# Causal multi-head attention, residual layer norm and quantised linear layer

A Trainium2 kernel in raw Bass for eight cores, and a series of changes to it. Each change is traced through the code, then its result is given.

Each core handles two sequences of 2048 rows in eight chunks of 512 query rows. For every pair of heads the tensor engine writes scores to PSUM banks 0 to 3, the scalar engine writes their exponentials to `PT`, GpSimd masks the diagonal blocks, and a second set of matmuls accumulates P·V in banks 4 and 5, which the vector engine normalises and a transposing DMA puts into `QO`. Between these, `Filler` objects run the projections, the output product, and the quantised layer in banks 6 and 7, with layer norms and quantisation of each 128-row tile in `Z` on the vector, scalar and GpSimd engines. The builder appends closures to one list per engine, guided by a model clock `st["now"]`. Order between engines comes only from semaphores: `bump` returns a token for an increment already emitted, and `wait` puts a `wait_ge` for it in front of the consumer.

## The inputs

The reference program's inputs, by name, type and shape, before any split over the cores:

~~~text
L0_attn_x: float32 [16, 2048, 1024]
L0_attn_WQ: float32 [1024, 1024]
L0_attn_WK: float32 [1024, 1024]
L0_attn_WV: float32 [1024, 1024]
L0_attn_WO: float32 [1024, 1024]
L0_ffn_w_int8: int32 [1024, 1024]
L0_ffn_weight_scale: float32 []
L0_ffn_bias: float32 [1024]
~~~

## The kernel

This version passes the check below. Parts that the changes do not touch are left out, as marked.

~~~python
import numpy as np
from contextlib import ExitStack
import concourse.bass as bass
import concourse.mybir as mybir
from concourse.bass_utils import run_bass_kernel_spmd
F32 = mybir.dt.float32
F16 = mybir.dt.float16
BF16 = mybir.dt.bfloat16
I32 = mybir.dt.int32
AF = mybir.ActivationFunctionType
ALU = mybir.AluOpType
AX = mybir.AxisListType
NCORE = 8
BPC = 2
S = 2048
D = 1024
EXP_SHIFT = -15.0
RNE = 1536.0
NCH = 8
NZ = 4
VS = 66
BASE = 16512
SIZES = (("wq", 16384), ("wk", 16384), ("wv", 16384), ("wo", 16384),
# ... lines 24 to 27 left out
OFF = {}
# ... lines 29 to 33 left out
class Filler:
    def __init__(self, name, ns, ready, pieces, done):
        self.name = name
        self.ns = ns
        self.ready = ready
        self.pieces = pieces
        self.done = done
def build_nc():
    nc = bass.Bass("TRN2", target_bir_lowering=False)
    x_h = nc.dram_tensor("x", [BPC, S, D], F32, kind="ExternalInput")
    xt_h = nc.dram_tensor("xt", [BPC, D, S], F32, kind="ExternalInput")
    wq_h = nc.dram_tensor("wqt", [D, D], F32, kind="ExternalInput")
    wk_h = nc.dram_tensor("wkt", [D, D], F32, kind="ExternalInput")
    wv_h = nc.dram_tensor("wvt", [D, D], F32, kind="ExternalInput")
    wo_h = nc.dram_tensor("wot", [D, D], F32, kind="ExternalInput")
    w8_h = nc.dram_tensor("w8t", [D, D], I32, kind="ExternalInput")
    ws_h = nc.dram_tensor("wsc", [1, 1], F32, kind="ExternalInput")
    bias_h = nc.dram_tensor("bias", [1, D], F32, kind="ExternalInput")
    y_h = nc.dram_tensor("y", [BPC, S, D], F32, kind="ExternalOutput")
    with ExitStack() as ctx:
        e = ctx.enter_context
        def at(name, shape, dtype, key, skip=0):
            return nc.alloc_sbuf_tensor_at(name, shape, dtype,
                                           offset=OFF[key] + skip)
        WQ = at("WQ", [128, 8192], BF16, "wq")
        WK = at("WK", [128, 8192], BF16, "wk")
        WV = at("WV", [128, 8192], BF16, "wv")
        WO = at("WO", [128, 8192], BF16, "wo")
        W8 = at("W8", [128, 8192], BF16, "w8")
        KT = at("KT", [128, 16384], BF16, "kt")
        VX = at("VX", [128, 16 * 16 * VS], BF16, "vx")
        XT0 = at("XT0", [128, 4096], BF16, "vx", 12 * 16 * VS * 2)
        XT1 = at("XT1", [128, 4096], BF16, "xt")
        QO = at("QO", [128, 8192], BF16, "qo")
        PT = at("PT", [128, 4096], BF16, "pt")
        OS = at("OS", [128, 1024], BF16, "os")
        Z = at("Z", [128, NZ * 1024], F32, "z")
        Q16 = at("Q16", [128, 1024], F16, "q16")
        QB = at("QB", [128, 1024], BF16, "q16")
        O6 = at("O6", [128, 1024], BF16, "q16")
        QT8 = at("QT8", [128, 2048], BF16, "qt8")
        BIAS = at("BIAS", [128, 1024], F32, "bias")
        MASK = at("MASK", [128, 128], BF16, "mask")
        IOT = at("IOT", [128, 128], I32, "iot")
        SM = at("SM", [128, 256], F32, "sm")
        EB = SM[:, 160:161]
        WS127 = SM[:, 161:162]
        WSB = SM[:, 162:163]
        NHALF = SM[:, 164:166]
        RINV = SM[:, 168:184]
        ps = e(nc.psum_tensor("ps", [128, 4096], F32))
        sem = {k: e(nc.semaphore("sem_" + k)) for k in
               ("t", "v", "s", "m", "x0a", "x0b", "xt", "xv", "wo", "w8", "cb", "bi")}
        for j in range(4):
            sem["wk%d" % j] = e(nc.semaphore("sem_wk%d" % j))
            sem["wq%d" % j] = e(nc.semaphore("sem_wq%d" % j))
        for j in range(2):
            sem["wv%d" % j] = e(nc.semaphore("sem_wv%d" % j))
        for j in range(8):
            sem["ot%d" % j] = e(nc.semaphore("sem_ot%d" % j))
        sem["tr"] = e(nc.semaphore("sem_tr"))
        for j in range(NZ):
            sem["xl%d" % j] = e(nc.semaphore("sem_xl%d" % j))
            sem["ys%d" % j] = e(nc.semaphore("sem_ys%d" % j))
# ... lines 98 to 101 left out
        def emit(engine, fn):
            ops[engine].append(fn)
        def bump(key, n=1):
            count[key] += n
            return (key, count[key])
        def wait(engine, *toks):
            for key, val in toks:
                if known[engine].get(key, 0) >= val:
                    continue
                known[engine][key] = val
                emit(engine, lambda eng, s=sem[key], val=val:
                     eng.wait_ge(s, val))
        def ap(t, off, *dims):
            return bass.AP(t, off, [list(d) for d in dims])
        def wslice(w_h, W, c0, c1, key):
            def f(eng):
                src = ap(w_h, c0, (D, 128), (128 * D, 8), (1, c1 - c0))
                dst = ap(W, c0, (8192, 128), (1024, 8), (1, c1 - c0))
                eng.dma_start(dst, src).then_inc(sem[key], 16)
            emit("g", f)
            return bump(key, 16)
        def xt_load(dst_t, g, k0, k1, key):
            b, qc = g // 4, g % 4
            def f(eng):
                src = ap(xt_h, b * D * S + k0 * 128 * S + qc * 512,
                         (S, 128), (128 * S, k1 - k0), (1, 512))
                dst = ap(dst_t, k0 * 512, (4096, 128), (512, k1 - k0),
                         (1, 512))
                eng.dma_start(dst, src).then_inc(sem[key], 16)
            emit("g", f)
            return bump(key, 16)
# ... lines 133 to 150 left out
        def f(eng):
            eng.iota(IOT[:, :], [[1, 128]],
                     channel_multiplier=-1).then_inc(sem["m"], 1)
        emit("g", f)
        tok_iota = bump("m")
        def f(eng):
            eng.dma_start(WSB, ap(ws_h, 0, (0, 128), (1, 1))
                          ).then_inc(sem["cb"], 16)
        emit("y", f)
        tok_cb = bump("cb", 16)
        def f(eng):
            eng.memset(EB, EXP_SHIFT)
            eng.memset(NHALF, -0.5)
            eng.memset(ap(VX, 64, (256 * VS, 128), (VS, 12 * 16), (1, 1)),
                       1.0).then_inc(sem["v"], 1)
# ... lines 166 to 168 left out
        def f(eng):
            eng.tensor_single_scalar(MASK[:, :], IOT[:, :], 0.0, ALU.is_ge)
            eng.tensor_scalar(WS127, WSB, 1.0 / 127.0, None,
                              ALU.mult).then_inc(sem["v"], 1)
        consts_fn = f
        ops["v"], vhead = [], ops["v"]
# ... lines 175 to 177 left out
        bg = []
        def later(ns, fn):
            timed.append((st["now"] + ns, len(timed), fn))
        def spend(ns):
            st["now"] += ns
            while True:
                due = [x for x in timed if x[0] <= st["now"]]
                if not due:
                    break
                x = min(due)
                timed.remove(x)
                x[2]()
            while (bg and st["now"] >= st["hold"]
                   and (st["dve"] <= st["now"] or len(bg) > 12)):
                cost, fn = bg.pop(0)
                dve_load(cost)
                fn()
        def dve_load(ns):
            st["dve"] = max(st["dve"], st["now"] - 800.0) + ns
        bank_free = {0: (), 1: ()}
        bank_time = {0: -1.0, 1: -1.0}
        main = []
        def bank_of(n):
            return ps[:, 3072 + n * 512:3072 + n * 512 + 512]
        def take(lst):
            for k, fl in enumerate(lst):
                if fl.ready():
                    return lst.pop(k)
            return None
        def open_bank(fl):
            held = st["open"][1] if st["open"] is not None else None
            n = min((k for k in (0, 1) if k != held),
                    key=lambda k: bank_time[k])
            wait("t", *bank_free[n])
            return [fl, n, list(fl.pieces(n))]
        def issue(cur):
            fl, n, pieces = cur
            ns, fn = pieces.pop(0)
            fn()
            st["now"] += ns
            if not pieces:
                bank_free[n] = (fl.done(n),)
                bank_time[n] = st["now"]
                if cur is st["open"]:
                    st["open"] = None
            spend(0.0)
            return ns
        def step():
            if st["open"] is None:
                fl = take(main)
                if fl is None:
                    return 0.0
                st["open"] = open_bank(fl)
            return issue(st["open"])
        def fill(budget):
            st["debt"] += budget
            while st["debt"] > 200.0:
                ns = step()
                if ns == 0.0:
                    st["debt"] = 0.0
                    break
                st["debt"] -= ns
        def left():
            n = sum(fl.ns for fl in main)
            if st["open"] is not None:
                n += sum(p[0] for p in st["open"][2])
            return n
# ... lines 245 to 255 left out
        def eight(n, lhs, rhs, toks):
            out = bank_of(n)
            def piece(p):
                def go():
                    if p == 0:
                        wait("t", *toks())
                    def f(eng):
                        for kk in (2 * p, 2 * p + 1):
                            mm = eng.matmul(out, lhs(kk), rhs(kk),
                                            start=(kk == 0), stop=(kk == 7),
                                            skip_group_check=True)
                        if p == 3:
                            mm.then_inc(sem["t"], 1)
                    emit("t", f)
                    if p == 3:
                        bump("t")
                return go
            return [(432.0, piece(p)) for p in range(4)]
        def t_tok():
            return ("t", count["t"])
        def evac_engine(g):
# ... lines 277 to 285 left out
            return "v"
        def copy_out(engine, dst, src, key):
            if engine == "s":
                emit("s", lambda eng: eng.copy(dst, src).then_inc(
# ... lines 290 to 298 left out
        def xt_of(g):
            return XT0 if g in in_v else XT1
        def proj_filler(which, g, i):
            W = WQ if which == "q" else WK
            X = xt_of(g)
            def pieces(n):
                return eight(
                    n,
                    lambda kk: W[:, kk * 1024 + i * 128:
                                 kk * 1024 + i * 128 + 128],
                    lambda kk: X[:, kk * 512:kk * 512 + 512],
                    lambda: (tok_w[which, i // 2],) + tok_xt[g])
# ... lines 311 to 326 left out
            def ready():
                if g not in xt_there:
                    return False
                if which == "q" and g >= 2:
                    return wo_left.get(g - 2, 8) == 0
                if which == "k" and g == 4:
                    return state["s_done"].get(3, -1) >= i
                return True
            return Filler((which, g, i), 1728.0, ready, pieces, done)
        def v_filler(g, r, dc):
            X = xt_of(g)
            def pieces(n):
                return eight(
                    n,
                    lambda kk: X[:, kk * 512 + r * 128:
                                 kk * 512 + r * 128 + 128],
                    lambda kk: WV[:, kk * 1024 + dc * 512:
                                  kk * 1024 + dc * 512 + 512],
                    lambda: (tok_w["v", dc],) + tok_xt[g])
# ... lines 346 to 360 left out
            def ready():
                if g not in xt_there:
                    return False
                if g == 4:
                    return state["o_done"].get(3, -1) >= dc * 4 + 3
                return True
# ... lines 367 to 369 left out
        def next_xt(g, t):
            if g in (2, 5):
# ... lines 372 to 375 left out
                tok_ones[g // 4] = bump("v")
            nxt = {0: 2, 1: 3, 3: 4, 4: 6, 6: 7}.get(g)
            if nxt is not None:
                wait("g", t)
                tok_xt[nxt] = (xt_load(xt_of(nxt), nxt, 0, 8,
                                       "xv" if nxt in in_v else "xt"),)
                later(12000.0, lambda: xt_there.add(nxt))
        tok_ones = {}
        def xt5_load(t):
            wait("g", t)
            tok_xt[5] = (xt_load(XT0, 5, 0, 8, "xv"),)
            later(12000.0, lambda: xt_there.add(5))
        subs = [(g, 0, 4) for g in range(NCH - 1)]
        subs += [(NCH - 1, 0, 2), (NCH - 1, 2, 1), (NCH - 1, 3, 1)]
        units = []
        for su, (g, q0, nq) in enumerate(subs):
            first_k = 4 * (g % 4) + q0
            for hp in range(8):
                if nq == 4:
                    kinds = ["d0", "d1", "d2"] + list(range(first_k))
                elif nq == 2:
                    kinds = ["e"] + list(range(0, first_k, 2))
                else:
                    kinds = ["f"] + list(range(first_k % 4, first_k, 4))
                for kd in kinds:
                    units.append((su, hp, kd))
        tok_exp, tok_pv, tok_mask = {}, {}, {}
        tok_oe, tok_ot = {}, {}
        def s_matmuls(u):
            su, hp, kd = units[u]
            g, q0, nq = subs[su]
            k0 = 4 * (g % 4) + q0
            if nq == 1:
                keys = ([k0] + list(range(k0 % 4)) if kd == "f"
                        else list(range(kd, kd + 4)))
                return [(k, j * 128, q0 * 128, 128)
                        for j, k in enumerate(keys)]
            if nq == 2:
                if kd == "e":
                    return [(k0, 0, q0 * 128, 256),
                            (k0 + 1, 256, q0 * 128 + 128, 128)]
                return [(kd, 0, q0 * 128, 256), (kd + 1, 256, q0 * 128, 256)]
            if kd == "d0":
                return [(k0, 0, 0, 512)]
            if kd == "d1":
                return [(k0 + 1, 128, 128, 384), (k0 + 3, 0, 384, 128)]
            if kd == "d2":
                return [(k0 + 2, 256, 256, 256)]
            return [(kd, 0, 0, 512)]
        def emit_s(u):
            su, hp, kd = units[u]
# ... lines 427 to 435 left out
            if u >= 2:
                wait("t", tok_exp[u - 2])
            else:
                wait("t", tok_const)
            sl = (g * 8 + hp) % 16
            def f(eng):
                for k, c0, q0, n in mm:
                    for s_ in range(2):
                        p0 = 64 * s_
                        last = eng.matmul(
                            ps[:, (u % 2) * 1024 + s_ * 512 + c0:
                               (u % 2) * 1024 + s_ * 512 + c0 + n],
                            KT[p0:p0 + 64, hp * 2048 + k * 128:
                               hp * 2048 + k * 128 + 128],
                            QO[p0:p0 + 64, sl * 512 + q0:
                               sl * 512 + q0 + n],
                            start=True, stop=True, skip_group_check=True)
                last.then_inc(sem["t"], 1)
            emit("t", f)
            tok = bump("t")
            if u + 1 == len(units) or units[u + 1][1] != hp:
                state["s_done"][su] = hp
            wait("s", tok)
            if u >= 4:
                wait("s", tok_pv[u - 4])
            elif u == 0:
                wait("s", tok_const)
            pt0 = (u % 4) * 1024
            s0 = (u % 2) * 1024
            if kd in ("d2", "e", "f"):
                c0, nc_ = {"d2": (256, 256), "e": (0, 384),
                           "f": (0, 128 * len(mm))}[kd]
                dst = ap(PT, pt0 + c0, (4096, 128), (512, 2), (1, nc_))
                src = ap(ps, s0 + c0, (4096, 128), (512, 2), (1, nc_))
            else:
                dst = PT[:, pt0:pt0 + 1024]
                src = ps[:, s0:s0 + 1024]
            emit("s", lambda eng: eng.activation(
                dst, src, AF.Exp, bias=EB, scale=0.125
            ).then_inc(sem["s"], 1))
            tok_exp[u] = bump("s")
            cols = sum(n for _, _, _, n in mm)
            exp_end[u] = (max(exp_end.get(u - 1, 0.0), st["now"] + 600.0)
                          + 60.0 + 1.97 * cols)
            if kd in ("d0", "d1", "d2", "e", "f"):
                wait("g", tok_exp[u], tok_consts2[0])
                m0, step_, nb = {"d0": (0, 128, 1), "d1": (0, 128, 2),
                                 "d2": (256, 128, 1), "e": (0, 256, 2),
                                 "f": (0, 128, 1)}[kd]
                blk = ap(PT, pt0 + m0, (4096, 128), (512, 2), (step_, nb),
                         (1, 128))
                msk = ap(MASK, 0, (128, 128), (0, 2), (0, nb), (1, 128))
                emit("g", lambda eng: eng.tensor_tensor(
                    blk, blk, msk, ALU.mult).then_inc(sem["m"], 1))
                tok_mask[u] = bump("m")
            spend(100.0 + 216.0)
        def pv_lists(u):
            su, hp, kd = units[u]
            g, q0, nq = subs[su]
            k0 = 4 * (g % 4) + q0
            if kd == "e":
                return [(k0, 1, 128)], [(k0, 0, 0), (k0 + 1, 1, 256)]
            if nq == 1:
                if kd == "f":
                    return ([(k, 0, 128 + k * 128) for k in range(k0 % 4)],
                            [(k0, 0, 0)])
                return [(kd + j, 0, j * 128) for j in range(4)], []
            if nq == 2:
                return [(kd + j, q, j * 256 + q * 128)
                        for j in range(2) for q in range(2)], []
            if kd == "d0":
                return [(k0, q, q * 128) for q in (1, 2, 3)], [(k0, 0, 0)]
            if kd == "d1":
                return ([(k0 + 1, 2, 256), (k0 + 1, 3, 384)],
                        [(k0 + 1, 1, 128), (k0 + 3, 3, 0)])
            if kd == "d2":
                return [(k0 + 2, 3, 384)], [(k0 + 2, 2, 256)]
            return [(kd, q, q * 128) for q in range(4)], []
        pv_count = {}
        exp_end = {}
        def o_place(su, hp):
            nq = subs[su][2]
            if nq == 4:
                return 2048, 512, False
            return 2048 + ((su * 8 + hp) % 2) * 512, nq * 65, True
        def emit_pv(u, items, last_of_unit):
            su, hp, kd = units[u]
            g, q0, nq = subs[su]
            b = g // 4
            if not items:
                return
            n0 = pv_count.get((su, hp), 0)
            pv_count[su, hp] = n0 + len(items)
            first_k = 4 * (g % 4) + q0
            total = first_k * nq + nq * (nq + 1) // 2
            i = su * 8 + hp
            if n0 == 0 and i:
                back = 2 if nq < 4 and subs[(i - 2) // 8][2] < 4 else 1
                wait("t", tok_oe[(i - back) // 8, (i - back) % 8])
            o_at, o_head, one = o_place(su, hp)
            wait("t", tok_exp[u])
            for k, _, _ in items:
                key = (b * 4 + k // 4, k % 4, hp // 4)
                force(("v",) + key)
                wait("t", tok_v[key])
                if k >= 12:
                    wait("t", tok_ones[b])
            pt0 = (u % 4) * 1024
            items = list(items)
            def f(eng):
                for j, (k, q, c0) in enumerate(items):
                    for s_ in range(2):
                        h = hp * 2 + s_
                        last = eng.matmul(
                            ps[:, o_at + s_ * o_head + q * 65:
                               o_at + s_ * o_head + q * 65 + 65],
                            PT[:, pt0 + s_ * 512 + c0:
                               pt0 + s_ * 512 + c0 + 128],
                            VX[:, (k * 16 + h) * VS:(k * 16 + h) * VS + 65],
                            start=(n0 + j == 0 and not (one and s_)),
                            stop=(n0 + j == total - 1
                                  and not (one and not s_)),
                            skip_group_check=True)
                last.then_inc(sem["t"], 1)
            emit("t", f)
            tok = bump("t")
            if last_of_unit:
                tok_pv[u] = tok
            if pv_count[su, hp] == total:
                st["hold"] = 0.0
                o_out(su, hp)
            elif total - pv_count[su, hp] <= 4:
                st["hold"] = st["now"] + 2000.0
            spend(60.0 * len(items))
        def o_out(su, hp):
            g, q0, nq = subs[su]
            i = su * 8 + hp
            state["o_done"][su] = hp
# ... lines 574 to 577 left out
            if su:
                wait("v", tok_ot[(i - 2) // 8, (i - 2) % 8])
            out, o_row, o0 = OS, 1024, (i % 2) * 512
            if su == 0 and i >= 2:
                out, o_row, o0 = ((O6, 1024, (i - 2) * 512) if i < 4 else
                                  (QT8, 2048, (i - 4) * 512))
            r0 = 168 + (i % 2) * 8
            o_at, o_head, _ = o_place(su, hp)
            def f(eng):
                eng.reciprocal(ap(SM, r0, (256, 128), (4, 2), (1, nq)),
                               ap(ps, o_at + 64, (4096, 128), (o_head, 2),
                                  (65, nq)))
                eng.drain()
                eng.tensor_tensor(
                    ap(out, o0, (o_row, 128), (64, 2), (128, nq), (1, 64)),
                    ap(ps, o_at, (4096, 128), (o_head, 2), (65, nq), (1, 64)),
                    ap(SM, r0, (256, 128), (4, 2), (1, nq), (0, 64)),
                    ALU.mult).then_inc(sem["v"], 1)
            emit("v", f)
            dve_load(350.0 + 160.0 * nq)
            tok_oe[su, hp] = bump("v")
            wait("y", tok_oe[su, hp])
            c0 = ((g * 8 + hp) % 16) * 512 + q0 * 128
            key = "ot%d" % (i % 2 if i >= 8 else i)
            emit("y", lambda eng: eng.dma_start_transpose(
                ap(QO, c0, (8192, 128), (128, nq), (1, 128)),
                out[:, o0:o0 + nq * 128]).then_inc(sem[key], 16))
            tok_ot[su, hp] = bump(key, 16)
            if hp == 7:
                later(5500.0 if su < len(subs) - 1 else 3800.0, lambda: state["ot_all"].add(su))
        tok_x, tok_store, tok_sm, tok_q16, tok_qt8 = {}, {}, {}, {}, {}
        tok_sm2, tok_out = {}, {}
        tflag = {"qt8": set(), "resid": set()}
        wo_left = {}
        def zt(n, c0=0, c1=1024):
            z0 = (n % NZ) * 1024
            return Z[:, z0 + c0:z0 + c1]
        def sm(n, c0, c1):
            s0 = (n % 4) * 40
            return SM[:, s0 + c0:s0 + c1]
        def rows(t_h, n, c0=0, c1=D):
            g, r = n // 4, n % 4
            return ap(t_h, (g // 4) * S * D + ((g % 4) * 512 + r * 128) * D
                      + c0, (D, 128), (1, c1 - c0))
        def x_load(n):
            if n >= 4 * NCH:
                return
            if n >= NZ:
                wait("y", tok_store[n - NZ])
            key = "xl%d" % (n % NZ)
            emit("y", lambda eng: eng.dma_start(
                zt(n), rows(x_h, n)).then_inc(sem[key], 16))
            tok_x[n] = bump(key, 16)
        def wo_filler(n, dc):
            g, r = n // 4, n % 4
            su = g if g < NCH - 1 else g + max(0, r - 1)
            def pieces(m):
                return eight(
                    m,
                    lambda kk: QO[:, ((g * 8 + kk) % 16) * 512 + r * 128:
                                  ((g * 8 + kk) % 16) * 512 + r * 128 + 128],
                    lambda kk: WO[:, kk * 1024 + dc * 512:
                                  kk * 1024 + dc * 512 + 512],
                    lambda: (tok_w["o"],) + tuple(tok_ot[su, h]
                                                  for h in range(8)))
            def done(m):
                wo_left[g] = wo_left.get(g, 8) - 1
                wait("v", t_tok(), tok_x[n])
                dve_load(750.0)
                z = zt(n, dc * 512, dc * 512 + 512)
                emit("v", lambda eng: eng.scalar_tensor_tensor(
                    z, bank_of(m), 1.0, z, ALU.mult, ALU.add
                ).then_inc(sem["v"], 1))
                tok = bump("v")
                z_half(n, dc)
                if dc == 1:
                    z_stats(n)
                return tok
            return Filler(("wo", n, dc), 1728.0,
                          lambda: su in state["ot_all"] and n in tok_x,
                          pieces, done)
        def z_half(n, j):
            z = zt(n, j * 512, j * 512 + 512)
            def stats(eng):
                eng.drain()
                eng.bn_stats(sm(n, 16 + 6 * j, 22 + 6 * j), z)
            def high(eng):
                eng.tensor_reduce(sm(n, 2 + j, 3 + j), z, AX.X, ALU.max)
            def low(eng):
                eng.tensor_reduce(sm(n, 4 + j, 5 + j), z, AX.X, ALU.min)
            for f in (stats, high, low):
                bg.append((690.0, lambda f=f: emit("v", f)))
        def z_stats(n):
            def col(j):
                return sm(n, j, j + 1)
            def f(eng):
                eng.drain()
                eng.bn_aggr(sm(n, 0, 2), sm(n, 16, 28))
                eng.tensor_tensor(col(2), col(2), col(3), ALU.max)
                eng.tensor_tensor(col(4), col(4), col(5), ALU.min)
                eng.drain()
                eng.tensor_scalar(col(30), col(1), 1e-5, None, ALU.add)
                eng.tensor_scalar(col(31), col(1), 1.0 + 1e-6, 1e-11,
                                  ALU.mult, ALU.add)
                eng.tensor_scalar(col(12), col(0), -1.0, None, ALU.mult)
                eng.tensor_scalar(col(8), col(2), col(0), None,
                                  ALU.subtract)
                eng.tensor_scalar(col(4), col(4), col(0), -1.0,
                                  ALU.subtract, ALU.mult)
                eng.drain()
                eng.tensor_tensor(col(9), col(8), col(4),
                                  ALU.max).then_inc(sem["v"], 1)
            def go():
                emit("v", f)
                wait("g", bump("v"))
                emit("g", lambda eng: eng.tensor_tensor(
                    sm(n, 6, 8), sm(n, 30, 32), NHALF, ALU.pow).then_inc(
                        sem["m"], 1))
                tok = bump("m")
# ... lines 697 to 699 left out
        def scales(n, tok):
            def col(j):
                return sm(n, j, j + 1)
            wait("v", tok)
            def f(eng):
                eng.tensor_scalar(col(10), col(9), col(7), 1e-5,
                                  ALU.mult, ALU.max)
                eng.drain()
                eng.reciprocal(col(11), col(10))
                eng.tensor_scalar(col(15), col(10), WS127, None, ALU.mult)
                eng.drain()
                eng.tensor_scalar(col(13), col(11), col(7), 127.0,
                                  ALU.mult, ALU.mult)
                eng.drain()
                eng.tensor_scalar(col(14), col(13), col(12), RNE,
                                  ALU.mult, ALU.add).then_inc(sem["v"], 1)
            emit("v", f)
            tok_sm[n] = bump("v")
            later(1500.0, lambda: quant(n))
        def quant(n):
            if n and n - 1 not in tok_qt8:
                later(300.0, lambda: quant(n))
                return
            if state["g"] % 4 == 3:
                bg.insert(0, (1000.0, lambda: quant_v(n)))
                return
            wait("s", tok_sm[n])
            if n:
                wait("s", tok_qt8[n - 1])
            emit("s", lambda eng: eng.activation(
                Q16[:, :], zt(n), AF.Identity, bias=sm(n, 14, 15),
                scale=sm(n, 13, 14)).then_inc(sem["s"], 1))
            tok_q16[n] = bump("s")
            quantized(n, 2200.0)
        def quant_v(n):
            if n:
                wait("v", tok_qt8[n - 1])
            def f(eng):
                eng.drain()
                eng.tensor_scalar(
                    Q16[:, :], zt(n), sm(n, 13, 14), sm(n, 14, 15), ALU.mult,
                    ALU.add).then_inc(sem["v"], 1)
            emit("v", f)
            tok_q16[n] = bump("v")
            quantized(n, 0.0)
        def quantized(n, ns):
            def integers():
                wait("v", tok_q16[n])
                emit("v", lambda eng: eng.tensor_scalar(
                    QB[:, :], Q16[:, :], -RNE, None, ALU.add).then_inc(
                        sem["v"], 1))
                turn(n, bump("v"))
            later(ns, lambda: bg.insert(0, (400.0, integers)))
            def resid(j):
                wait("v", tok_q16[n], tok_bias)
                z = zt(n, j * 512, j * 512 + 512)
                emit("v", lambda eng: eng.scalar_tensor_tensor(
                    z, z, sm(n, 6, 7), BIAS[:, j * 512:j * 512 + 512],
                    ALU.mult, ALU.add))
                if j == 1:
                    tflag["resid"].add(n)
            def queue_resid():
                bg.append((750.0, lambda: resid(0)))
                bg.append((750.0, lambda: resid(1)))
            later(ns + 300.0, queue_resid)
        def turn(n, tok):
            if n >= 2 and n - 2 not in tok_ffn:
                later(300.0, lambda: turn(n, tok))
                return
            wait("y", tok)
            if n >= 2:
                wait("y", tok_ffn[n - 2])
            t0 = (n % 2) * 1024
            emit("y", lambda eng: eng.dma_start_transpose(
                ap(QT8, t0, (2048, 128), (128, 8), (1, 128)),
                QB[:, :]).then_inc(sem["tr"], 16))
            tok_qt8[n] = bump("tr", 16)
            later(4000.0, lambda: tflag["qt8"].add(n))
        tok_ffn = {}
        def ffn_filler(n, dc):
            def pieces(m):
                return eight(
                    m,
                    lambda kk: QT8[:, (n % 2) * 1024 + kk * 128:
                                   (n % 2) * 1024 + kk * 128 + 128],
                    lambda kk: W8[:, kk * 1024 + dc * 512:
                                  kk * 1024 + dc * 512 + 512],
                    lambda: (tok_w["8"], tok_qt8[n]))
# ... lines 788 to 793 left out
                def f(eng):
                    if dc == 0:
                        eng.drain()
                    eng.scalar_tensor_tensor(
                        z, bank_of(m), sm(n, 15, 16), z, ALU.mult, ALU.add
                    ).then_inc(sem["v"], 1)
# ... lines 800 to 808 left out
        def y_half(n, j):
            def f(eng):
                eng.drain()
                eng.bn_stats(sm(n, 16 + 6 * j, 22 + 6 * j),
                             zt(n, j * 512, j * 512 + 512))
            bg.append((690.0, lambda: emit("v", f)))
        def y_stats(n):
            def f(eng):
                eng.drain()
                eng.bn_aggr(sm(n, 28, 30), sm(n, 16, 28))
                eng.drain()
                eng.tensor_scalar(sm(n, 30, 31), sm(n, 29, 30), 1e-5, None,
                                  ALU.add).then_inc(sem["v"], 1)
            def go():
                emit("v", f)
# ... lines 824 to 838 left out
        def out(n, on_act):
            if n == 4 * NCH - 1:
                wait("s", tok_sm2[n])
                emit("s", lambda eng: eng.activation(
                    zt(n, 0, 512), zt(n, 0, 512), AF.Identity,
                    bias=sm(n, 32, 33), scale=sm(n, 31, 32)).then_inc(
                        sem["s"], 1))
                t0 = bump("s")
                wait("v", tok_sm2[n])
                emit("v", lambda eng: eng.tensor_scalar(
                    zt(n, 512, 1024), zt(n, 512, 1024), sm(n, 28, 29),
                    sm(n, 31, 32), ALU.subtract, ALU.mult).then_inc(
                        sem["v"], 1))
                store(n, bump("v"), 512, 1024)
                store(n, t0, 0, 512)
            elif on_act:
                wait("s", tok_sm2[n])
                emit("s", lambda eng: eng.activation(
                    zt(n), zt(n), AF.Identity, bias=sm(n, 32, 33),
                    scale=sm(n, 31, 32)).then_inc(sem["s"], 1))
                store(n, bump("s"))
            else:
                def go():
                    wait("v", tok_sm2[n])
                    emit("v", lambda eng: eng.tensor_scalar(
                        zt(n), zt(n), sm(n, 28, 29), sm(n, 31, 32),
                        ALU.subtract, ALU.mult).then_inc(sem["v"], 1))
                    store(n, bump("v"))
                bg.append((900.0, go))
        def store(n, tok, c0=0, c1=1024):
            wait("y", tok)
            key = "ys%d" % (n % NZ)
            emit("y", lambda eng: eng.dma_start(
                rows(y_h, n, c0, c1), zt(n, c0, c1)).then_inc(sem[key], 16))
            tok_store[n] = bump(key, 16)
            later(4000.0, lambda: x_load(n + NZ))
        state["s_done"], state["o_done"] = {}, {}
        state["ot_all"] = set()
        tok_consts2 = [None]
        ops["v"] = vhead
        emit("v", consts_fn)
        tok_consts2[0] = bump("v")
        for i in range(8):
            main.append(proj_filler("k", 0, i))
            main.append(proj_filler("q", 0, i))
        for dc in range(2):
            for r in range(4):
# ... lines 886 to 895 left out
        def chunk_list(g):
            P = [4 * (g - 1) + r for r in range(4)]
            wo = [[wo_filler(n, dc) for dc in range(2)] for n in P] \
                if g else [[]] * 4
            ff = [[ffn_filler(n, dc) for dc in range(2)] for n in P] \
                if g else [[]] * 4
            if g + 1 < NCH:
                k = [[proj_filler("k", g + 1, i)] for i in range(8)]
                q = [[proj_filler("q", g + 1, i)] for i in range(8)]
                v = [[v_filler(g + 1, r, dc)] for dc in range(2)
                     for r in range(4)]
            else:
                k = q = v = [[]] * 8
            late = []
            if g == 3:
                order = [wo[0], wo[1], k[0], ff[0], wo[2], k[1],
                         ff[1], wo[3], k[2], q[0], ff[2],
                         q[1], k[3], q[2], ff[3], v[0], v[1], q[3],
                         v[2], v[3]]
                late = [v[4], v[5], v[6], v[7], k[4], q[4], k[5], q[5],
                        k[6], q[6], k[7], q[7]]
            else:
                order = [wo[0], wo[1], k[0], k[1], k[2], k[3], ff[0],
                         wo[2], k[4], k[5], ff[1], k[6], wo[3], k[7],
                         v[0], ff[2], v[1], v[2], v[3], ff[3],
                         v[4], v[5], v[6], v[7], q[0], q[1], q[2], q[3]]
                late = [q[4], q[5], q[6], q[7]]
                if g == NCH - 1:
                    order = [wo[0], wo[1], ff[0], wo[2], ff[1], wo[3],
                             ff[2], ff[3]]
                if g == NCH - 2:
                    order = [wo[0], wo[1], wo[2]] + order[2:7] + order[8:]
                if g == 2:
                    order, late = order + late, []
            return sum(order, []), sum(late, [])
        def behind(tiles):
            fl = [wo_filler(n, dc) for n in tiles for dc in range(2)]
            fl += [ffn_filler(n, dc) for n in tiles for dc in range(2)]
            return fl
        carry = []
        pairs = {}
        for p in range(len(units) // 2):
            pairs.setdefault(subs[units[2 * p][0]][0], []).append(p)
        npair = len(units) // 2
        def pv_pair(p, gap, between=None):
            if p < 0:
                gap()
                if between is not None:
                    between()
                gap()
                return
            c, d = 2 * p, 2 * p + 1
            cu, cm = pv_lists(c)
            du, dm = pv_lists(d)
            emit_pv(c, cu, not cm)
            if units[c][:2] != units[d][:2]:
                if cm:
                    wait("t", tok_mask[c])
                    emit_pv(c, cm, True)
                gap()
                if between is not None:
                    between()
                emit_pv(d, du, not dm)
            else:
                gap()
                if between is not None:
                    between()
                emit_pv(d, du, not dm)
                if cm:
                    wait("t", tok_mask[c])
                    emit_pv(c, cm, True)
            if dm:
                wait("t", tok_mask[d])
                emit_pv(d, dm, True)
            gap()
        for g in range(NCH):
            state["g"] = g
            mine, late = chunk_list(g)
            if g == NCH - 1:
                mine += carry
                carry = []
                tiles = [4 * g, 4 * g + 1, 4 * g + 2]
                mine += behind(tiles)
            main.extend(carry)
            main.extend(mine)
            carry = late
            gaps = [2 * len(pairs[g])]
            def gap():
                ns = left() / max(1, gaps[0])
                if g == NCH - 1:
                    ns = min(ns, 600.0)
                fill(ns)
                gaps[0] -= 1
            for p in pairs[g]:
                emit_s(2 * p)
                if g % 4 == 3:
                    pv_pair(p - 1, gap, lambda p=p: emit_s(2 * p + 1))
                else:
                    emit_s(2 * p + 1)
                    pv_pair(p - 1, gap)
        state["g"] = NCH
        def gap():
            fill(1728.0)
        pv_pair(npair - 1, gap)
        main.extend(behind([4 * NCH - 1]))
        idle = [0]
        def warm():
            if idle[0] == 0:
                wait("t", tok_exp[len(units) - 1], tok_exp[len(units) - 2])
            idle[0] += 1
            emit("t", lambda eng: eng.matmul(
                ps[:, 0:512], WO[:, 0:128], WO[:, 0:512], start=True,
                stop=True, skip_group_check=True))
        while main or st["open"] or timed or bg:
            if step() == 0.0:
                if main and idle[0] < (12 if len(main) > 2 else 57):
                    warm()
                    spend(216.0)
                else:
                    spend(100.0)
        for n in range(4 * NCH - NZ, 4 * NCH):
            wait("y", tok_store[n])
        @block.tensor
        def _(eng):
            for fn in ops["t"]:
                fn(eng)
        @block.vector
        def _(eng):
            for fn in ops["v"]:
                fn(eng)
        @block.scalar
        def _(eng):
            for fn in ops["s"]:
                fn(eng)
        @block.gpsimd
        def _(eng):
            for fn in ops["g"]:
                fn(eng)
        @block.sync
        def _(eng):
            for fn in ops["y"]:
                fn(eng)
    return nc
_NC_CACHE = None
def kernel(L0_attn_x, L0_attn_WQ, L0_attn_WK, L0_attn_WV, L0_attn_WO,
# ... lines 1041 to 1051 left out
    if _NC_CACHE is None:
        _NC_CACHE = build_nc()
# ... lines 1054 to 1066 left out
~~~

## The check

Each version is built for the chip and then run in the instruction-level simulator with its race detector on. The run must end, and the outputs must be finite and agree with the reference within bounds. A version can fail by a data race (a PSUM bank conflict among them), a semaphore race, a deadlock, NaN or inf, wrong values, a read of memory that it has not written, or a refusal by the build. The simulator fills memory that was never written with NaN and refuses most reads of bytes that still belong to an earlier tile.

## Change 1, to the kernel above

~~~diff
--- before.py
+++ after.py
@@ -920,11 +920,6 @@
                          v[0], ff[2], v[1], v[2], v[3], ff[3],
                          v[4], v[5], v[6], v[7], q[0], q[1], q[2], q[3]]
                 late = [q[4], q[5], q[6], q[7]]
-                if g == NCH - 1:
-                    order = [wo[0], wo[1], ff[0], wo[2], ff[1], wo[3],
-                             ff[2], ff[3]]
-                if g == NCH - 2:
-                    order = [wo[0], wo[1], wo[2]] + order[2:7] + order[8:]
                 if g == 2:
                     order, late = order + late, []
             return sum(order, []), sum(late, [])
@@ -972,19 +967,14 @@
             state["g"] = g
             mine, late = chunk_list(g)
             if g == NCH - 1:
-                mine += carry
-                carry = []
-                tiles = [4 * g, 4 * g + 1, 4 * g + 2]
-                mine += behind(tiles)
+                mine += behind([4 * g, 4 * g + 1])
             main.extend(carry)
             main.extend(mine)
             carry = late
-            gaps = [2 * len(pairs[g])]
+            todo = 2 * len(pairs[g])
+            gaps = [todo]
             def gap():
-                ns = left() / max(1, gaps[0])
-                if g == NCH - 1:
-                    ns = min(ns, 600.0)
-                fill(ns)
+                fill(left() / max(1, gaps[0]))
                 gaps[0] -= 1
             for p in pairs[g]:
                 emit_s(2 * p)
@@ -997,22 +987,10 @@
         def gap():
             fill(1728.0)
         pv_pair(npair - 1, gap)
-        main.extend(behind([4 * NCH - 1]))
-        idle = [0]
-        def warm():
-            if idle[0] == 0:
-                wait("t", tok_exp[len(units) - 1], tok_exp[len(units) - 2])
-            idle[0] += 1
-            emit("t", lambda eng: eng.matmul(
-                ps[:, 0:512], WO[:, 0:128], WO[:, 0:512], start=True,
-                stop=True, skip_group_check=True))
+        main.extend(behind([4 * NCH - 2, 4 * NCH - 1]))
         while main or st["open"] or timed or bg:
             if step() == 0.0:
-                if main and idle[0] < (12 if len(main) > 2 else 57):
-                    warm()
-                    spend(216.0)
-                else:
-                    spend(100.0)
+                spend(100.0)
         for n in range(4 * NCH - NZ, 4 * NCH):
             wait("y", tok_store[n])
         @block.tensor
~~~

The change removes the special filler orders of the last two chunks, the 600 ns cap and the `warm` matmuls, puts `carry` ahead in the last chunk, and leaves two tiles for the end. Two things are to be checked: whether each query projection overwrites its `QO` slot only after all `wo` fillers reading it, and whether every filler left in `main` becomes ready so the final loop ends.

Queries of chunk `g` sit in `QO` slots `(g * 8 + hp) % 16`, so chunk 7 takes slots 8 to 15, the slots chunk 5's `wo` fillers read. `ready` admits a query projection of chunk 2 or later only at `wo_left.get(g - 2, 8) == 0`, a count each of the eight `wo` fillers lowers by one in `done`. Their matmuls precede the projection's on the queue, and the Trainium skill's page "TensorE: Matmul & The Clock Gate" states that matmuls complete in program order. Moving `carry` ahead passes only chunk 6's `wo`, which read slots 0 to 7, and its `ff` fillers, which read `QT8` and `W8`.

With `k`, `q` and `v` empty, the general order of the last chunk is exactly the removed list. The two tail tiles have `su` 8 and 9 of the ten `subs`, and both enter `ot_all` by `later`. `take` steps over an unready filler, and every idle pass runs `spend(100.0)`, which moves `st["now"]`, fires `timed` and drains `bg`. `quant` looks back one tile, `turn` two, and `x_load` follows the store four tiles back, so the lowest unfinished tile can always advance.

Verdict: it passes the check.

Result: the version passed the check.

## Change 2, on top of change 1

~~~diff
--- before.py
+++ after.py
@@ -400,7 +400,7 @@
                 for kd in kinds:
                     units.append((su, hp, kd))
         tok_exp, tok_pv, tok_mask = {}, {}, {}
-        tok_oe, tok_ot = {}, {}
+        tok_oa, tok_oe, tok_ot = {}, {}, {}
         def s_matmuls(u):
             su, hp, kd = units[u]
             g, q0, nq = subs[su]
@@ -529,9 +529,11 @@
             first_k = 4 * (g % 4) + q0
             total = first_k * nq + nq * (nq + 1) // 2
             i = su * 8 + hp
+            before = None
             if n0 == 0 and i:
                 back = 2 if nq < 4 and subs[(i - 2) // 8][2] < 4 else 1
-                wait("t", tok_oe[(i - back) // 8, (i - back) % 8])
+                before = ((i - back) // 8, (i - back) % 8)
+                wait("t", (tok_oe if nq < 4 else tok_oa)[before])
             o_at, o_head, one = o_place(su, hp)
             wait("t", tok_exp[u])
             for k, _, _ in items:
@@ -542,9 +544,9 @@
                     wait("t", tok_ones[b])
             pt0 = (u % 4) * 1024
             items = list(items)
-            def f(eng):
-                for j, (k, q, c0) in enumerate(items):
-                    for s_ in range(2):
+            def head(s_):
+                def f(eng):
+                    for j, (k, q, c0) in enumerate(items):
                         h = hp * 2 + s_
                         last = eng.matmul(
                             ps[:, o_at + s_ * o_head + q * 65:
@@ -556,8 +558,13 @@
                             stop=(n0 + j == total - 1
                                   and not (one and not s_)),
                             skip_group_check=True)
-                last.then_inc(sem["t"], 1)
-            emit("t", f)
+                    if s_ == 1:
+                        last.then_inc(sem["t"], 1)
+                return f
+            emit("t", head(0))
+            if before is not None:
+                wait("t", tok_oe[before])
+            emit("t", head(1))
             tok = bump("t")
             if last_of_unit:
                 tok_pv[u] = tok
@@ -588,13 +595,17 @@
                                ap(ps, o_at + 64, (4096, 128), (o_head, 2),
                                   (65, nq)))
                 eng.drain()
-                eng.tensor_tensor(
-                    ap(out, o0, (o_row, 128), (64, 2), (128, nq), (1, 64)),
-                    ap(ps, o_at, (4096, 128), (o_head, 2), (65, nq), (1, 64)),
-                    ap(SM, r0, (256, 128), (4, 2), (1, nq), (0, 64)),
-                    ALU.mult).then_inc(sem["v"], 1)
+                for s_ in range(2):
+                    eng.tensor_tensor(
+                        ap(out, o0 + s_ * 64, (o_row, 128), (128, nq),
+                           (1, 64)),
+                        ap(ps, o_at + s_ * o_head, (4096, 128), (65, nq),
+                           (1, 64)),
+                        ap(SM, r0 + s_ * 4, (256, 128), (1, nq), (0, 64)),
+                        ALU.mult).then_inc(sem["v"], 1)
             emit("v", f)
             dve_load(350.0 + 160.0 * nq)
+            tok_oa[su, hp] = bump("v")
             tok_oe[su, hp] = bump("v")
             wait("y", tok_oe[su, hp])
             c0 = ((g * 8 + hp) % 16) * 512 + q0 * 128
@@ -869,7 +880,7 @@
             wait("y", tok)
             key = "ys%d" % (n % NZ)
             emit("y", lambda eng: eng.dma_start(
-                rows(y_h, n, c0, c1), zt(n, c0, c1)).then_inc(sem[key], 16))
+                rows(y_h, n), zt(n)).then_inc(sem[key], 16))
             tok_store[n] = bump(key, 16)
             later(4000.0, lambda: x_load(n + NZ))
         state["s_done"], state["o_done"] = {}, {}
~~~

The change issues PV matmuls head by head with a new token `tok_oa` from a split normalisation, and makes `store` always transfer the full tile row. Two things are to be checked: whether `tok_oa` covers every vector read of the bank that `head(0)` overwrites, and whether each `store` for tile `4 * NCH - 1` reads only `Z` columns whose writer the sync queue has awaited.

For `nq == 4`, head 0 is in bank 4 and head 1 in bank 5. The reciprocal and the first `tensor_tensor` are all that read bank 4, and `tok_oa` counts that `tensor_tensor`. For `nq < 4` the heads share a bank and `head(0)` waits for `tok_oe`. The first place holds.

In `out`, tile `4 * NCH - 1` is split: the scalar engine rewrites `zt(n, 0, 512)`, counted as `t0`, and the vector engine rewrites `zt(n, 512, 1024)`. Each waits only for `tok_sm2[n]`, so neither follows the other. `store(n, bump("v"), 512, 1024)` comes first, and its `wait("y", tok)` names the vector count alone. Its DMA now reads `zt(n)`, all 1024 columns. `t0` is a fresh count that the sync queue awaits only in the second `store`, so columns 0 to 511 are read while the activation may still be writing them.

The second `store` also rewrites the same rows of `y` without waiting for the first DMA. That fault lies one transfer later, so the read of `Z` is met first.

Verdict: it fails with a data race.

Result: the version failed with a data race.

~~~text
RaceCondition: Single-core race (core 0)
READ(Z_55) without proper synchronization with prior op WRITE(Z_55) which is Activation instruction #701, but this READ is only synchronized with Activation instructions through #700. The current op is SDMA packets on HWDGE queue of SP (qSPDynamicHW) engines 0,1,2,3,4,5,6,7,8,9,10,11,12,13,14,15 (#177 on engine 0).
Prior Instruction I-13850 : ACT Activation out=[dt.float32@Z_55_set+3072:[[4096, 128], [1, 512]]] in=[dt.float32@Z_55_set+3072:[[4096, 128], [1, 512]], dt.float32@SM_63_set+152:[[256, 128], [1, 1]], dt.float32@SM_63_set+151:[[256, 128], [1, 1]], 0] func=ActivationFunctionType.Identity  update:S[sem_s]++1
[cut]
~~~

## Change 3, to the kernel above

~~~diff
--- before.py
+++ after.py
@@ -205,9 +205,7 @@
                     return lst.pop(k)
             return None
         def open_bank(fl):
-            held = st["open"][1] if st["open"] is not None else None
-            n = min((k for k in (0, 1) if k != held),
-                    key=lambda k: bank_time[k])
+            n = min((0, 1), key=lambda k: bank_time[k])
             wait("t", *bank_free[n])
             return [fl, n, list(fl.pieces(n))]
         def issue(cur):
@@ -386,17 +384,15 @@
             tok_xt[5] = (xt_load(XT0, 5, 0, 8, "xv"),)
             later(12000.0, lambda: xt_there.add(5))
         subs = [(g, 0, 4) for g in range(NCH - 1)]
-        subs += [(NCH - 1, 0, 2), (NCH - 1, 2, 1), (NCH - 1, 3, 1)]
+        subs += [(NCH - 1, 0, 2), (NCH - 1, 2, 2)]
         units = []
         for su, (g, q0, nq) in enumerate(subs):
             first_k = 4 * (g % 4) + q0
             for hp in range(8):
                 if nq == 4:
                     kinds = ["d0", "d1", "d2"] + list(range(first_k))
-                elif nq == 2:
+                else:
                     kinds = ["e"] + list(range(0, first_k, 2))
-                else:
-                    kinds = ["f"] + list(range(first_k % 4, first_k, 4))
                 for kd in kinds:
                     units.append((su, hp, kd))
         tok_exp, tok_pv, tok_mask = {}, {}, {}
@@ -405,11 +401,6 @@
             su, hp, kd = units[u]
             g, q0, nq = subs[su]
             k0 = 4 * (g % 4) + q0
-            if nq == 1:
-                keys = ([k0] + list(range(k0 % 4)) if kd == "f"
-                        else list(range(kd, kd + 4)))
-                return [(k, j * 128, q0 * 128, 128)
-                        for j, k in enumerate(keys)]
             if nq == 2:
                 if kd == "e":
                     return [(k0, 0, q0 * 128, 256),
@@ -462,9 +453,8 @@
                 wait("s", tok_const)
             pt0 = (u % 4) * 1024
             s0 = (u % 2) * 1024
-            if kd in ("d2", "e", "f"):
-                c0, nc_ = {"d2": (256, 256), "e": (0, 384),
-                           "f": (0, 128 * len(mm))}[kd]
+            if kd in ("d2", "e"):
+                c0, nc_ = (256, 256) if kd == "d2" else (0, 384)
                 dst = ap(PT, pt0 + c0, (4096, 128), (512, 2), (1, nc_))
                 src = ap(ps, s0 + c0, (4096, 128), (512, 2), (1, nc_))
             else:
@@ -477,11 +467,10 @@
             cols = sum(n for _, _, _, n in mm)
             exp_end[u] = (max(exp_end.get(u - 1, 0.0), st["now"] + 600.0)
                           + 60.0 + 1.97 * cols)
-            if kd in ("d0", "d1", "d2", "e", "f"):
+            if kd in ("d0", "d1", "d2", "e"):
                 wait("g", tok_exp[u], tok_consts2[0])
                 m0, step_, nb = {"d0": (0, 128, 1), "d1": (0, 128, 2),
-                                 "d2": (256, 128, 1), "e": (0, 256, 2),
-                                 "f": (0, 128, 1)}[kd]
+                                 "d2": (256, 128, 1), "e": (0, 256, 2)}[kd]
                 blk = ap(PT, pt0 + m0, (4096, 128), (512, 2), (step_, nb),
                          (1, 128))
                 msk = ap(MASK, 0, (128, 128), (0, 2), (0, nb), (1, 128))
@@ -495,11 +484,6 @@
             k0 = 4 * (g % 4) + q0
             if kd == "e":
                 return [(k0, 1, 128)], [(k0, 0, 0), (k0 + 1, 1, 256)]
-            if nq == 1:
-                if kd == "f":
-                    return ([(k, 0, 128 + k * 128) for k in range(k0 % 4)],
-                            [(k0, 0, 0)])
-                return [(kd + j, 0, j * 128) for j in range(4)], []
             if nq == 2:
                 return [(kd + j, q, j * 256 + q * 128)
                         for j in range(2) for q in range(2)], []
@@ -630,7 +614,7 @@
             tok_x[n] = bump(key, 16)
         def wo_filler(n, dc):
             g, r = n // 4, n % 4
-            su = g if g < NCH - 1 else g + max(0, r - 1)
+            su = g if g < NCH - 1 else g + r // 2
             def pieces(m):
                 return eight(
                     m,
@@ -734,12 +718,9 @@
         def quant_v(n):
             if n:
                 wait("v", tok_qt8[n - 1])
-            def f(eng):
-                eng.drain()
-                eng.tensor_scalar(
-                    Q16[:, :], zt(n), sm(n, 13, 14), sm(n, 14, 15), ALU.mult,
-                    ALU.add).then_inc(sem["v"], 1)
-            emit("v", f)
+            emit("v", lambda eng: eng.tensor_scalar(
+                Q16[:, :], zt(n), sm(n, 13, 14), sm(n, 14, 15), ALU.mult,
+                ALU.add).then_inc(sem["v"], 1))
             tok_q16[n] = bump("v")
             quantized(n, 0.0)
         def quantized(n, ns):
@@ -974,8 +955,7 @@
             if g == NCH - 1:
                 mine += carry
                 carry = []
-                tiles = [4 * g, 4 * g + 1, 4 * g + 2]
-                mine += behind(tiles)
+                mine += behind([4 * g, 4 * g + 1])
             main.extend(carry)
             main.extend(mine)
             carry = late
@@ -997,7 +977,8 @@
         def gap():
             fill(1728.0)
         pv_pair(npair - 1, gap)
-        main.extend(behind([4 * NCH - 1]))
+        last_two = behind([4 * NCH - 2, 4 * NCH - 1])
+        main.extend(last_two)
         idle = [0]
         def warm():
             if idle[0] == 0:
@@ -1008,7 +989,9 @@
                 stop=True, skip_group_check=True))
         while main or st["open"] or timed or bg:
             if step() == 0.0:
-                if main and idle[0] < (12 if len(main) > 2 else 57):
+                most = {8: 8, 4: 38, 2: 44}.get(
+                    sum(fl in last_two for fl in main), 0)
+                if idle[0] < most:
                     warm()
                     spend(216.0)
                 else:
~~~

The change splits the last chunk into two halves of two query blocks, picks banks in `open_bank` by `bank_time` alone, removes the drain in `quant_v`, and retunes `warm`. Two things are to be checked: whether `open_bank` never returns the bank of a filler still in `st["open"]` when `force` runs, and whether the `sm` columns written by `scales` have landed before `quant_v` reads them.

`open_bank` takes the smaller `bank_time`, and `issue` updates `bank_time[n]` only when `pieces` is empty. `step` calls it only while `st["open"] is None`, so on that route no bank is held. A half-issued filler keeps its old time, so a call from `force` in that state would return the held bank and destroy its partial sum. The second place needs no such state, only a tile quantised under `state["g"] % 4 == 3` with neither a wait that covers `scales` nor a drain of another closure between `scales` and `quant_v`.

`scales` writes `col(13)`, drains, then writes `col(14)`, counted as `tok_sm[n]`. `quant` takes the branch to `quant_v` before reaching `wait("s", tok_sm[n])`. `quant_v` waits only for `tok_qt8[n - 1]`; when that transpose was emitted before `scales(n)`, its completion says nothing of `col(14)`. The `later(1500.0, ...)` is model time and emits no instruction.

For such a tile the `tensor_scalar` reads `sm(n, 14, 15)` as a per-partition scalar, on the engine that just wrote it, with neither semaphore nor drain between. The Trainium skill's page "VectorE: DVE Perf Modes" reports such an operand read stale from the preceding op: an unordered read after write on `SM`.

Verdict: it fails with a data race.

Result: the version failed with a data race.

~~~text
RaceCondition: Single-core race (core 0)
READ(SM_63) without proper synchronization with prior op WRITE(SM_63) which is DVE instruction #447, but this READ is only synchronized with DVE instructions through #446.
Prior Instruction I-10534 : DVE TensorScalarPtr out=[dt.float32@SM_63_set+94:[[256, 128], [1, 1]]] in=[dt.float32@SM_63_set+93:[[256, 128], [1, 1]], dt.float32@SM_63_set+92:[[256, 128], [1, 1]], 1536] op0=AluOpType.mult reverse0=False op1=AluOpType.add reverse1=False apply_transpose=False is_tensor_scalar_addr=False is_scalar_tensor_tensor=False is_tensor_tensor_scan=False negate_second_output=False  update:S[sem_v]++1
[cut]
~~~
